# Fewer single-block groups at the start: first MLP groups re-paired, with the early tensor, vector and store schedule rearranged to match

A Trainium2 kernel in raw Bass, reviewed for correctness before it was run.

## The reference

~~~python
import numpy as np
import jax
import jax.numpy as jnp
def _softmax(x, axis=-1):
    return jax.nn.softmax(x, axis=axis)
def _gelu(x):
    return jax.nn.gelu(x, approximate=True)
def _silu(x):
    return jax.nn.silu(x)
def _sigmoid(x):
    return jax.nn.sigmoid(x)
def _layernorm(x, axis=-1, eps=1e-05):
    m = jnp.mean(x, axis=axis, keepdims=True)
    v = jnp.var(x, axis=axis, keepdims=True)
    return (x - m) / jnp.sqrt(v + eps)
def _scatter_add(tgt, idx, src, axis=0):
    return tgt.at[idx].add(src)
def _segment_sum(src, seg, n):
    return jax.ops.segment_sum(src, seg, n)
kernel_name = 'mk_gnn_preln_d1_gnn_r8_a14c38'
def setup_inputs(seed: int=0):
    np.random.seed(seed)
    _w = jnp.asarray
    def _rec_inputs():
        import jax
        import jax.numpy as jnp
        _gk = jax.random.key(seed)
        x = -0.000202 + 1 * jax.random.normal(jax.random.fold_in(_gk, 1), (6250, 128), jnp.float32)
        _s = jax.random.randint(jax.random.fold_in(_gk, 2), (50000,), 0, 6250, jnp.int32)
        _d = jax.random.randint(jax.random.fold_in(_gk, 3), (50000,), 0, 6250, jnp.int32)
        _loop = jnp.arange(6250, dtype=jnp.int32)
        src = jnp.concatenate([_s, _d, _loop])
        dst = jnp.concatenate([_d, _s, _loop])
        _o = jnp.argsort(dst, stable=True)
        src = src[_o]
        dst = dst[_o]
        edge_attr_128 = -8.16379e-05 + 0.999858 * jax.random.normal(jax.random.fold_in(_gk, 12), (106250, 128), jnp.float32)
        return (x, src, dst, edge_attr_128)
    x, src, dst, edge_attr_128 = _rec_inputs()
    def _L0_gnn_setup():
        import jax, jax.numpy as jnp
        import numpy as np
        N_NODES = 6250
        N_EDGES = 100000
        F_X = 128
        F_E = 128
        HIDDEN = 512
        F_OUT = 128
        key = jax.random.key(seed)
        k1, k2, k3, k4, k5, k6 = jax.random.split(key, 6)
        nodes = jax.random.normal(k1, (N_NODES, F_X), dtype=jnp.float32)
        edge_attr = jax.random.normal(k2, (N_EDGES, F_E), dtype=jnp.float32)
        senders = jax.random.randint(k3, (N_EDGES,), 0, N_NODES, dtype=jnp.int32)
        receivers = jax.random.randint(k4, (N_EDGES,), 0, N_NODES, dtype=jnp.int32)
        W1 = jax.random.normal(k5, (F_E + F_X, HIDDEN), dtype=jnp.float32) * (1.0 / np.sqrt(F_E + F_X))
        b1 = jnp.zeros((HIDDEN,), dtype=jnp.float32)
        W2 = jax.random.normal(k6, (HIDDEN, F_OUT), dtype=jnp.float32) * (1.0 / np.sqrt(HIDDEN))
        b2 = jnp.zeros((F_OUT,), dtype=jnp.float32)
        return {'nodes': nodes, 'edge_attr': edge_attr, 'senders': senders, 'receivers': receivers, 'W1': W1, 'b1': b1, 'W2': W2, 'b2': b2}
    _L0_gnn_all = _L0_gnn_setup()
    _L0_gnn_in = {k: v for k, v in _L0_gnn_all.items() if k in ('W1', 'b1', 'W2', 'b2')}
    del _L0_gnn_all
    return {'x': x, 'src': src, 'dst': dst, 'edge_attr_128': edge_attr_128, 'L0_gnn_W1': _L0_gnn_in['W1'], 'L0_gnn_b1': _L0_gnn_in['b1'], 'L0_gnn_W2': _L0_gnn_in['W2'], 'L0_gnn_b2': _L0_gnn_in['b2']}
def reference(x, src, dst, edge_attr_128, L0_gnn_W1, L0_gnn_b1, L0_gnn_W2, L0_gnn_b2):
    import jax
    import jax.numpy as jnp
    def _L0_gnn_ref(nodes, edge_attr, senders, receivers, W1, b1, W2, b2):
        import jax, jax.numpy as jnp
        import numpy as np
        N_NODES = 6250
        N_EDGES = 100000
        F_X = 128
        F_E = 128
        HIDDEN = 512
        F_OUT = 128
        agg = jax.ops.segment_sum(edge_attr, receivers, num_segments=N_NODES)
        x = jnp.concatenate([agg, nodes], axis=1)
        h = jax.nn.relu(x @ W1 + b1)
        return h @ W2 + b2
    h = jnp.maximum(_layernorm(x, axis=-1), 0.0)
    x = x + _L0_gnn_ref(h, edge_attr_128, src, dst, L0_gnn_W1, L0_gnn_b1, L0_gnn_W2, L0_gnn_b2)
    return x
_drawn_inputs = setup_inputs
def setup_inputs(seed=0):
    import zlib
    import numpy as np
    out = dict(_drawn_inputs(seed))
    spreads = {'L0_gnn_b1': (0.0, 0.1), 'L0_gnn_b2': (0.0, 0.1)}
    factors = {}
    for name, (base, spread) in spreads.items():
        noise = np.random.default_rng([zlib.crc32(name.encode()), seed]).standard_normal(out[name].shape)
        drawn = base * np.exp(spread * noise) if base else spread * noise
        out[name] = jnp.asarray(drawn.astype(out[name].dtype))
    for name, factor in factors.items():
        out[name] = (out[name] * factor).astype(out[name].dtype)
    return out
~~~

## The kernel before

This version passed the check below.

Parts that the change does not touch are left out, as marked.

~~~python
from contextlib import ExitStack
import concourse.bass as bass
from concourse import mybir
P = 128
F32 = mybir.dt.float32
F32R = mybir.dt.float32r
I32 = mybir.dt.int32
ALU = mybir.AluOpType
ACT = mybir.ActivationFunctionType
AX_X = mybir.AxisListType.X
G = 3
CHUNK = P * G
W = 32
TILES = 4
ROUND = TILES * CHUNK
RING = 8
HOTS = 8
BLOCK = 2 * P
SLACK = 3 * CHUNK
WIDE = 512
CLEARS = 8
def graph_layer(nc, x, dst, edge_attr, W1, b1, W2, b2, out):
    N, F = x.shape
    E = edge_attr.shape[0]
    H = W1.shape[1]
    HT = H // P
    MEAN = E // N
    FULL = E // CHUNK
    REST = E - FULL * CHUNK
    GR = 7
    KREST = REST // GR
    NR = FULL // TILES
    NROUNDS = NR + 1
    NB = -(-N // BLOCK)
    NLAST = N - (NB - 1) * BLOCK
    NWIDE = -(-(N + W) // WIDE)
    CC = FULL - 2 * P
    assert F == P and H == HT * P and HT == 4 and E == MEAN * N
    assert FULL % TILES == 0 and REST == KREST * GR and 0 < KREST <= P and 0 < CC <= P
    assert NLAST % 2 == 0 and NB % 2 == 1
    def rounds_by(b):
        if b >= NB - 1:
            return NROUNDS
        need = MEAN * BLOCK * (b + 1) + SLACK
        return min(-(-need // ROUND), NR)
    for b in range(NB - 1):
        assert ROUND * rounds_by(b) - SLACK >= MEAN * BLOCK * (b + 1) or rounds_by(b) == NROUNDS
    ROUNDS = [list(range(rounds_by(b - 1) if b else 0, rounds_by(b))) for b in range(NB)]
    assert max(len(r) for r in ROUNDS) <= 4
    def chunks_of(r):
        return [FULL] if r == NR else list(range(r * TILES, (r + 1) * TILES))
    def chunks_by(b):
        return min(rounds_by(b) * TILES, FULL) + (rounds_by(b) == NROUNDS)
    def width(b):
        return NLAST // 2 if isinstance(b, int) and b == NB - 1 else P
    ONES = 3
    NS = (NB + ONES) // 2
    assert (NB - ONES) % 2 == 0
    def blocks_of(s):
        if isinstance(s, int) and s < ONES:
            return [s]
        return [s * 2 - ONES, s * 2 - ONES + 1]
    def start_of(s):
        return s * BLOCK if isinstance(s, int) and s < ONES else s * (2 * BLOCK) - ONES * BLOCK
    def group_of(b):
        return b if b < ONES else (b + ONES) // 2
    def group1(k):
        b = k - 1
        return group_of(b) if b >= 0 and blocks_of(group_of(b))[-1] == b else None
    def group2(k):
        return group1(k - 1)
    EARLY = ONES
    FLAG = 19
    assert group1(FLAG) is not None and group2(FLAG) is None
    def cols_of(s):
        return sum(2 * width(b) for b in blocks_of(s))
    def alone(s):
        return isinstance(s, int) and s < ONES
    def place(b):
        first = BLOCK if b >= ONES and (b - ONES) % 2 else 0
        return slice(first, first + 2 * width(b))
    with ExitStack() as ctx:
        def sb(name, shape, dt=F32):
            return ctx.enter_context(nc.sbuf_tensor(name, shape, dt))
        def sem(name):
            return ctx.enter_context(nc.semaphore(name))
# ... lines 87 to 113 left out
        agg_lo = sb("agg_lo", [P, 2 * BLOCK], F32R)
        w2 = sb("w2", [P, HT, F])
        b1_row = sb("b1_row", [HT, P])
        b1_col = sb("b1_col", [P, HT])
        b2_all = sb("b2_all", [P, F])
        negmean = sb("negmean", [P, 2, 2])
# ... lines 120 to 125 left out
        xn = sb("xn", [P, 2, 2, F])
        hidden = sb("hidden", [P, HT, 2 * BLOCK])
        outrow = sb("outrow", [P, 2, 2 * F])
        early = hidden[:, :, :].rearrange("p t n -> p (t n)").bitcast(I32)
# ... lines 130 to 141 left out
        bank = [ctx.enter_context(nc.psum_tensor(f"bank{i}", [P, 512], F32)) for i in range(8)]
# ... lines 143 to 150 left out
        misc_ps = bank[5][:, 384:512]
        b1_ps = hid_ps[3][:, 0:HT]
        b2_ps = hid_ps[3][:, P:2 * P]
        def rows_of(s):
            if alone(s):
                return outrow[:, s % 2:s % 2 + 1, :]
            return outrow_2 if isinstance(s, int) and (s - ONES) % 2 == 0 else outrow[:, :, :]
        def hidden_of(s, t):
            if alone(s):
# ... lines 160 to 196 left out
        residual_ready = sem("residual_ready")
        b1_ready = sem("b1_ready")
        ones_ready = sem("ones_ready")
        b2_spread = sem("b2_spread")
        b2_ready = sem("b2_ready")
        w1_hi_ready = sem("w1_hi_ready")
        w1_ready = sem("w1_ready")
# ... lines 204 to 208 left out
        hidden_summed = sem("hidden_summed")
        hidden_ready = sem("hidden_ready")
        out_summed = sem("out_summed")
        out_added = sem("out_added")
        last_summed = sem("last_summed")
        last_added = sem("last_added")
        over_read = sem("over_read")
        stored_one = [sem(f"stored_one{i}") for i in range(2)]
        stored_pair = [sem(f"stored_pair{i}") for i in range(2)]
        stored_last = sem("stored_last")
# ... lines 219 to 237 left out
        def _(sp):
            def load(r):
                if r >= RING:
                    sp.wait_ge(round_summed, r - RING + 1)
                slot = r % RING
                if r == NR:
                    sp.dma_start(edges[0:KREST, slot, 0:GR * F], rest_v).then_inc(edges_landed[slot], 16)
                else:
                    sp.dma_start(edges[:, slot, :].rearrange("p (t n) -> p t n", t=TILES),
                                 rounds_v[:, r, :, :]).then_inc(edges_landed[slot], 16)
            def load_x(b):
                if b - 3 >= 4:
                    sp.wait_ge(x_landed[b % 4], 16 * ((b - 3) // 4))
                sp.dma_start(xs[:, b, :], x_v[:, b, :]).then_inc(x_landed[b % 4], 16)
            def load_w1(half):
                sp.dma_start(w1[:, half, :], W1[half * P:(half + 1) * P, :]).then_inc(w1_landed[half], 16)
            def store(n, s):
                sp.wait_ge(out_added, n + 1)
                bs, rows = blocks_of(s), rows_of(s)
                first_pass = isinstance(n, int) and n < NS
                if isinstance(s, int) and s == NS - 1:
                    done = stored_last if first_pass else stored
                    sp.dma_start(out_v[:, bs[0], :], rows[:, 0, :]).then_inc(done, 16)
                    sp.wait_ge(last_added, 1 if first_pass else 2)
                    sp.dma_start(out_last_v, rows[0:width(NB - 1), 1, :]).then_inc(done, 16)
                elif len(bs) == 1:
                    done = stored_one[s % 2] if first_pass else stored
                    sp.dma_start(out_v[:, s, :], rows[:, 0, :]).then_inc(done, 16)
                else:
                    done = stored_pair[(s - ONES) % 2] if first_pass else stored
                    sp.dma_start(out_v[:, bass.ds(bs[0], 2), :], rows).then_inc(done, 16)
            sp.dma_start(dstA[:, :], dst[0:P * CHUNK].rearrange("(c e) -> c e", e=CHUNK)).then_inc(dst_landed[0], 16)
            load(0)
            load_w1(1)
            sp.dma_start(xs[:, 1:3, :], x_v[:, 1:3, :]).then_inc(x_next_landed, 16)
            for r in range(1, 4):
                load(r)
# ... lines 275 to 278 left out
            load(6)
            sp.dma_start(w2[:, :, :], W2.rearrange("(t p) f -> p t f", p=P)).then_inc(w2_landed, 16)
            load(7)
            for k in range(NB):
                if k + 4 < NB - 1:
                    load_x(k + 4)
                if k + 4 == NB - 1:
                    sp.dma_start(xs[0:NLAST // 2, NB - 1, :], x_last_v).then_inc(x_last_landed, 16)
                early = k <= EARLY + 1
                if early and group2(k - 1) is not None:
                    store(group2(k - 1), group2(k - 1))
                for r in ROUNDS[k]:
                    if r + RING < NROUNDS:
                        load(r + RING)
                if not early and group2(k - 1) is not None:
                    store(group2(k - 1), group2(k - 1))
            store(NS - 2, NS - 2)
            sp.wait_ge(flag_ready, 1)
            again = sp.value_load(flag[0:1, 0:1], min_val=0, max_val=1)
            store(NS - 1, NS - 1)
            for i in range(2):
                sp.wait_ge(stored_one[i], 16 * ((ONES + 1 - i) // 2))
                sp.wait_ge(stored_pair[i], 16 * ((NS - 1 - ONES + 1 - i) // 2))
            sp.wait_ge(stored_last, 32)
            with sp.If(again > 0):
                with sp.Fori(0, FULL) as c:
                    sp.wait_ge(wide_summed, c * NWIDE + 1)
                    sp.dma_start(edges[:, 0:1, 0:G * F], chunks_v[:, bass.ds(c, 1), :]).then_inc(wide_landed, 16)
                sp.wait_ge(wide_summed, FULL * NWIDE + 1)
                sp.dma_start(edges[0:KREST, 0, 0:GR * F], rest_v).then_inc(wide_landed, 16)
                for s in range(ONES):
                    store(NS + s, s)
                with sp.Fori(ONES, NS - 1) as s:
                    store(NS + s, s)
                store(2 * NS - 1, NS - 1)
                sp.wait_ge(stored, 16 * (NS + 1))
        @block.gpsimd
        def _(pool):
            def spread(b):
                w, par = width(b), b % 2
                pool.wait_ge(stats_ready, b + 1)
                if b >= 2:
                    pool.wait_ge(xn_ready, b - 1)
                nc.gpsimd.tensor_scalar(var[0:w, par, :], meanvar[0:w, par, :, 1], 1e-5, None,
                                        ALU.add).then_inc(var_ready, 1)
                nc.gpsimd.tensor_scalar(negmean[0:w, par, :], meanvar[0:w, par, :, 0], -1.0, None,
                                        ALU.mult).then_inc(var_ready, 1)
                pool.wait_ge(var_ready, 2 * b + 2)
# ... lines 327 to 341 left out
            n = NWIDE * WIDE // CLEARS
            def clear(first, last):
                for i in range(first, last):
                    nc.gpsimd.memset(aggT[:, i * n:(i + 1) * n], 0.0).then_inc(agg_cleared, 1)
            clear(0, 2)
# ... lines 347 to 353 left out
        def _(act):
# ... lines 355 to 382 left out
            def round_agg(b, added, halves, n):
                act.wait_ge(agg_added, added)
                if not (isinstance(n, int) and n == 0):
                    act.wait_ge(hidden_summed, n * HT)
                nc.scalar.activation(agg_hi[:, halves].rearrange("f (j p) -> f j p", j=2),
                                     aggT[:, bass.ds(b * BLOCK, halves.stop - halves.start)
                                          ].rearrange("f (p j) -> f j p", j=2), ACT.Copy).then_inc(agg_hi_ready, 1)
            def relu(n, s):
                cols = cols_of(s)
                for t in range(HT):
                    act.wait_ge(hidden_summed, n * HT + t + 1)
                    if t == 0 and not (isinstance(n, int) and n == 0):
                        act.wait_ge(out_summed, n)
                    nc.scalar.activation(hidden[:, t, 0:cols], hidden_of(s, t), ACT.Relu,
                                         bias=b1_col[:, t:t + 1]).then_inc(hidden_ready, 1)
            def round_w1(half):
                act.wait_ge(w1_landed[half], 16)
# ... lines 400 to 407 left out
            act.wait_ge(b2_spread, 1)
            nc.scalar.activation(b1_col[:, :], b1_ps, ACT.Copy).then_inc(b1_ready, 1)
            nc.scalar.activation(b2_all[:, :], b2_ps, ACT.Copy).then_inc(b2_ready, 1)
            copy_sums(0)
            round_w1(0)
            normalise(2)
            act.wait_ge(b1_ready, 1)
            for k in range(1, NB):
                early = k <= EARLY
                if k >= 3:
                    h_out(k)
                if not early:
                    copy_sums(k)
                round_agg(k - 1, chunks_by(k - 1), place(k - 1), group_of(k - 1))
                if group1(k) is not None:
                    relu(group1(k), group1(k))
                if k == 1:
# ... lines 425 to 433 left out
            with act.If(again > 0):
                act.wait_ge(wide_added, FULL * NWIDE + NWIDE + 1)
                def again_group(n, s):
                    if not (isinstance(n, int) and n == NS):
                        act.wait_ge(stored, 16 * (n - NS))
                    for i, b in enumerate(blocks_of(s)):
                        round_agg(b, FULL + 1, slice(i * BLOCK, i * BLOCK + 2 * width(b)), n)
                    relu(n, s)
                for s in range(ONES):
                    again_group(NS + s, s)
                with act.Fori(ONES, NS - 1) as s:
                    again_group(NS + s, s)
                again_group(2 * NS - 1, NS - 1)
        @block.vector
        def _(dve):
# ... lines 449 to 466 left out
            def stats(b):
                w, par = width(b), b % 2
                if b == 0:
                    dve.wait_ge(x_first_landed, 16)
                elif b < 3:
                    dve.wait_ge(x_next_landed, 16)
                elif b == NB - 1:
                    dve.wait_ge(x_last_landed, 16)
                else:
# ... lines 476 to 484 left out
            def add_b2(b):
                w = width(b)
                dve.wait_ge(xn_ready, b + 1)
                if b == 0:
                    dve.wait_ge(b2_ready, 1)
                r = xs[0:w, b, :].rearrange("p (j f) -> p j f", j=2)
                nc.vector.tensor_tensor(r, r, b2_all[0:w, :].unsqueeze(1).to_broadcast([w, 2, F]),
# ... lines 492 to 496 left out
                nc.vector.tensor_tensor(hT_lo[:, cols], tr_ps[:, 0:2 * w], hT_hi[:, cols].bitcast(F32),
                                        ALU.subtract).then_inc(hT_lo_ready, 1)
            def rest_of_agg(n, b, halves):
                dve.wait_ge(agg_hi_ready, n + 1)
                split = lambda t: t.rearrange("f (j p) -> f j p", j=2)
                nc.vector.tensor_tensor(split(agg_lo[:, halves]),
                                        aggT[:, bass.ds(b * BLOCK, halves.stop - halves.start)
                                             ].rearrange("f (p j) -> f j p", j=2),
                                        split(agg_hi[:, halves].bitcast(F32)), ALU.subtract).then_inc(agg_lo_ready, 1)
            def finish(n, s):
                bs = blocks_of(s)
                dve.wait_ge(out_summed, n + 1)
                if isinstance(n, int):
                    dve.wait_ge(residual_ready, min(bs[-1] + 1, NB))
                    if len(bs) == 1 and 2 <= n < ONES:
                        dve.wait_ge(stored_one[n % 2], 16 * (n // 2))
                    if n == ONES + 1:
                        dve.wait_ge(stored_one[0], 16 * ((ONES + 1) // 2))
                        dve.wait_ge(stored_one[1], 16 * (ONES // 2))
                    if ONES + 2 <= n < NS:
                        dve.wait_ge(stored_pair[(n - ONES) % 2], 16 * ((n - ONES) // 2))
                rows = rows_of(s)
                if isinstance(s, int) and s == NS - 1:
                    w = width(bs[1])
                    nc.vector.tensor_tensor(rows[:, 0, :], out_ps[:, 0:2 * F], xs[:, bs[0], :],
                                            ALU.add).then_inc(out_added, 1)
                    dve.wait_ge(last_summed, 1 if n < NS else 2)
                    nc.vector.tensor_tensor(rows[0:w, 1, :], last_ps[0:w, 0:2 * F], xs[0:w, bs[1], :],
                                            ALU.add).then_inc(last_added, 1)
                    return
                if len(bs) == 1:
                    ins = nc.vector.tensor_tensor(rows[:, 0, :], out_ps[:, 0:2 * F], xs[:, s, :], ALU.add)
                else:
                    ins = nc.vector.tensor_tensor(rows, out_ps[:, :].rearrange("p (b f) -> p b f", b=2),
                                                  xs[:, bass.ds(bs[0], 2), :], ALU.add)
                ins.then_inc(out_added, 1)
            def load_bases(k):
                first, last = (chunks_by(k - 1) if k else 0), chunks_by(k)
                _, bases = nc.values_load_multi_w_load_instructions(
                    base_tab[0:1, first:last], engines=[dve.engine], min_val=0, max_val=N - 1,
                    skip_runtime_bounds_check_because="clamped when written")
                return bases
            def add_sums(k, bases):
                first, last = (chunks_by(k - 1) if k else 0), chunks_by(k)
                dve.wait_ge(sums_turned, k + 1)
                if k:
                    dve.wait_ge(agg_added, first)
                order = list(range(first, last, 2)) + list(range(first + 1, last, 2))
                for n, c in enumerate(order):
                    if c == first + 1:
                        dve.wait_ge(agg_added, first + n)
                    win = aggT[:, bass.ds(bases[c - first], W)]
                    at = (c - first) * W
                    nc.vector.tensor_tensor(win, turn_ps[:, at:at + W], win, ALU.add).then_inc(agg_added, 1)
            def relative(i, d, col, rel):
                dve.wait_ge(dst_landed[i], 16)
                link(nc.vector.tensor_copy(col[:, 0:1], d[:, 0:1]))
                nc.vector.tensor_scalar(rel[:, :], d[:, :], col[:, 0:1], None, ALU.subtract).then_inc(rel_ready, 1)
            def turned_ab(i, done, first=0, last=P):
                nc.vector.tensor_copy(
                    relT[:, i * P + first:i * P + last, :].rearrange("p c g -> p g c"),
                    rel_ps[i][:, 0:G * P].rearrange("p (g c) -> p g c", c=P)[:, :, first:last]).then_inc(done, 1)
            def turned_cd(done):
                nc.vector.tensor_copy(relT[:, 2 * P:FULL, :].rearrange("p c g -> p g c"),
# ... lines 561 to 570 left out
            def overrun_limit(col, lim):
                if lim is None:
                    link(nc.vector.tensor_scalar(col[:, 3:4], col[:, 0:1], float(-MEAN), float(FULL * CHUNK - SLACK),
                                                 ALU.mult, ALU.add))
# ... lines 575 to 598 left out
            relative(3, dstD, colD, relD)
            rest_of_h(1)
            dve.wait_ge(rel_turned, 2)
            turned_ab(1, rel_copied)
            stats(2)
            dve.wait_ge(rel_copied, 2)
            build(4)
            dve.wait_ge(bases_ready, 1)
            bases = load_bases(0)
            for k in range(1, NB):
                if k == 1:
                    dve.wait_ge(agg_cleared, CLEARS)
                add_sums(k - 1, bases)
                if k == 1:
                    rest_of_w1(0)
                if k >= 3:
                    rest_of_h(k)
                rest_of_agg(k - 1, k - 1, place(k - 1))
                if 2 <= k <= EARLY:
                    finish(group2(k), group2(k))
                if k == 1:
                    build(5)
                    build(6)
                    dve.wait_ge(rel_turned, 3)
                    dve.wait_ge(bases_turned, 2)
                    turned_cd(rel_copied)
                    nc.vector.tensor_scalar(base_tab[:, P:FULL], row_ps[0:1, P:FULL], 0.0, float(N - 1), ALU.max,
                                            ALU.min).then_inc(bases_ready, 1)
                    nc.vector.tensor_scalar(base_tab[:, FULL:FULL + 1], colD[:, 0:1], 0.0, float(N - 1), ALU.max,
                                            ALU.min).then_inc(bases_ready, 1)
                    dve.wait_ge(rel_copied, 5)
                    build(7)
                    build(8)
                elif k == 2:
                    build(9)
                if 2 <= k < NB - 1:
                    for r in ROUNDS[k + 1]:
                        build(r)
                if k + 2 < NB:
                    stats(k + 2)
                add_b2(k - 1)
                if k == 6:
                    overrun_top(colA, relA)
                if k == 7:
                    overrun_low(colA, relA)
                if k == 8:
                    dve.wait_ge(limit_ready, 1)
                    overrun_limit(colA, limit[:, 0:1])
                if k == 9:
                    overrun_top(colB, relB)
                if k == 10:
                    overrun_low(colB, relB)
# ... lines 651 to 661 left out
                if k == 16:
                    overrun_limit(colD, None)
                if k == 17:
                    apart = w1[0:1, 0, 0:FULL - 1]
                    link(nc.vector.tensor_tensor(apart, base_tab[:, 2:FULL + 1], base_tab[:, 0:FULL - 1],
                                                 ALU.subtract))
                    link(nc.vector.tensor_reduce(over[:, 2:3], apart, AX_X, ALU.min))
                    link(nc.vector.tensor_scalar(over[:, 2:3], over[:, 2:3], -1.0, float(W), ALU.mult, ALU.add))
                if k == FLAG:
                    dve.wait_ge(overrun_turned, 1)
                    nc.vector.tensor_reduce(over[:, 0:1], row_ps[0:1, 0:FULL], AX_X, ALU.max).then_inc(over_read, 1)
                    dve.wait_ge(overrun_ready, 4)
                    link(nc.vector.tensor_copy(over[:, 1:2], colD[:, 5:6]))
                    dve.wait_ge(over_read, 1)
                    link(nc.vector.tensor_reduce(colD[:, 6:7], over[:, :], AX_X, ALU.max))
                    nc.vector.tensor_scalar(flag[:, :], colD[:, 6:7], 0.0, None, ALU.is_gt).then_inc(flag_ready, 1)
                if k == 1:
                    rest_of_h(2)
                    dve.wait_ge(bases_ready, 3)
                bases = load_bases(k)
                if k > EARLY and group2(k) is not None:
                    finish(group2(k), group2(k))
            add_sums(NB - 1, bases)
            rest_of_agg(NB - 1, NB - 1, place(NB - 1))
            add_b2(NB - 1)
            finish(NS - 1, NS - 1)
            dve.wait_ge(flag_ready, 1)
            again = dve.value_load(flag[0:1, 0:1], min_val=0, max_val=1)
            with dve.If(again > 0):
                dve.wait_ge(round_summed, NROUNDS)
                for col, rel in ((colA, relA), (colB, relB), (colC, relC), (colD, relD)):
                    nc.vector.tensor_scalar(rel[:, :], rel[:, :], col[:, 0:1], None, ALU.add).then_inc(wide_rel_ready, 1)
                for j in range(NWIDE):
                    nc.vector.memset(wide_base[:, j:j + 1], float(j * WIDE)).then_inc(wide_rel_ready, 1)
                dve.wait_ge(agg_hi_ready, NB)
                nc.vector.memset(aggT[:, :], 0.0).then_inc(wide_added, 1)
                dve.wait_ge(wide_turned, 1)
                turned_ab(0, wide_copied)
                turned_ab(1, wide_copied)
# ... lines 701 to 703 left out
                def wide(c, of, p, g):
                    with dve.Fori(0, NWIDE) as j:
                        n = c * NWIDE + j
                        dve.wait_ge(wide_added, n + 1)
                        nc.vector.tensor_scalar(wide_dst[0:p, 0:g], of, wide_base[0:p, bass.ds(j, 1)], None,
                                                ALU.subtract).then_inc(wide_dst_ready, 1)
                        dve.wait_ge(wide_dst_ready, n + 1)
# ... lines 711 to 721 left out
                def again_group(n, s):
                    for i, b in enumerate(blocks_of(s)):
                        rest_of_agg(NB + b, b, slice(i * BLOCK, i * BLOCK + 2 * width(b)))
                    finish(n, s)
                for s in range(ONES):
                    again_group(NS + s, s)
                with dve.Fori(ONES, NS - 1) as s:
                    again_group(NS + s, s)
                again_group(2 * NS - 1, NS - 1)
        @block.tensor
        def _(pe):
# ... lines 733 to 744 left out
            def turn_columns_bc(i):
                nc.tensor.transpose(row_ps[0:1, P:2 * P], colB[:, i:i + 1], ident[:, :])
                return nc.tensor.transpose(row_ps[0:1, 2 * P:FULL], colC[:, i:i + 1], ident[0:CC, 0:CC])
            def sum_rounds(k, first=0, last=4):
                if k >= 1 and first == 0:
                    pe.wait_ge(sums_copied, k)
                for i, r in list(enumerate(ROUNDS[k]))[first:last]:
                    slot, hots = r % RING, r % HOTS
                    cols = slice(i * F, (i + 1) * F)
# ... lines 754 to 767 left out
                    ins.then_inc(round_summed, 1)
            def turn_sums(k):
                pe.wait_ge(sums_copied, k + 1)
                if k >= 1:
                    pe.wait_ge(agg_added, chunks_by(k - 1))
                rows = W if k == NB - 1 else P
                for i in range(len(ROUNDS[k])):
                    ins = nc.tensor.transpose(turn_ps[:, i * F:i * F + rows], sums[0:rows, k % 2, i * F:(i + 1) * F],
                                              ident[0:rows, 0:rows])
                ins.then_inc(sums_turned, 1)
            def turn_x(b):
                w, par = width(b), b % 2
                pe.wait_ge(xn_ready, b + 1)
                if b >= 1:
                    pe.wait_ge(hT_lo_ready, b)
                for j in range(2):
                    ins = nc.tensor.transpose(tr_ps[:, j * w:(j + 1) * w], xn[0:w, par, j, :], ident[0:w, 0:w])
                ins.then_inc(h_turned, 1)
            def layer1_h(n, s, first=0, last=HT):
                here = bass.ds(start_of(s), cols_of(s))
                if isinstance(n, int) and n == 2:
                    pe.wait_ge(hidden_ready, HT)
                elif not isinstance(n, int) or n > 2:
                    pe.wait_ge(hidden_ready, n * HT)
                if isinstance(n, int) and n < NS:
                    pe.wait_ge(hT_lo_ready, blocks_of(s)[-1] + 1)
                for t in range(first, last):
                    to = slice(t * P, (t + 1) * P)
                    opens = t % 2 == 0 or not alone(s)
                    products = ((w1_hi, hT_hi), (w1_hi, hT_lo), (w1_lo, hT_hi))
                    for i, (wt, v) in enumerate(products):
                        nc.tensor.matmul(hidden_of(s, t), wt[:, 1, to], v[:, here], start=(opens and i == 0), stop=False)
            def layer1_agg(n, s, done):
                cols = cols_of(s)
                pe.wait_ge(agg_lo_ready, done)
                for t in range(HT):
                    to = slice(t * P, (t + 1) * P)
                    closes = t % 2 == 1 or not alone(s)
                    products = ((w1_hi, agg_hi), (w1_hi, agg_lo), (w1_lo, agg_hi))
                    for i, (wt, v) in enumerate(products):
                        ins = nc.tensor.matmul(hidden_of(s, t), wt[:, 0, to], v[:, 0:cols], start=False,
                                               stop=(closes and i == 2))
                    if closes:
                        ins.then_inc(hidden_summed, 2 if alone(s) else 1)
            def layer2(n, s):
                if not (isinstance(n, int) and n == 0):
                    pe.wait_ge(out_added, n)
                ends = isinstance(s, int) and s == NS - 1
                at = 0
                for i, b in enumerate(blocks_of(s)):
                    w = width(b)
                    o = last_ps if ends and i else out_ps[:, 2 * i * F:2 * (i + 1) * F]
                    if ends and i and n >= NS:
                        pe.wait_ge(last_added, 1)
                    for j in range(2):
                        for t in range(HT):
                            if i == 0 and j == 0:
                                pe.wait_ge(hidden_ready, n * HT + t + 1)
                            ins = nc.tensor.matmul(o[0:w, j * F:(j + 1) * F], hidden[:, t, at:at + w], w2[:, t, :],
                                                   start=(t == 0), stop=(t == HT - 1))
                        at += w
                    if ends and i == 0:
# ... lines 830 to 839 left out
            idle(3, hid_ps[3])
            sum_rounds(0, 0, 1)
            pe.wait_ge(rel_ready, 2)
            turn_ab(1, relB).then_inc(rel_turned, 1)
            idle(2, hid_ps[3])
            turn_x(0)
            idle(8, hid_ps[3])
            sum_rounds(0, 1, 2)
            pe.wait_ge(w1_ready, 1)
            layer1_h(0, 0)
            turn_x(1)
            sum_rounds(0, 2, 3)
            pe.wait_ge(b1_landed, 16)
            pe.wait_ge(bases_ready, 1)
            nc.tensor.transpose(b1_ps, b1_row[:, :], ident[0:HT, 0:HT])
            pe.wait_ge(b2_landed, 16)
            pe.wait_ge(ones_ready, 1)
            nc.tensor.matmul(b2_ps, ones, b2_row, start=True, stop=True).then_inc(b2_spread, 1)
            pe.wait_ge(rel_ready, 4)
            turn_cd().then_inc(rel_turned, 1)
            turn_columns_bc(0).then_inc(bases_turned, 1)
            sum_rounds(0, 3, 4)
            pe.wait_ge(rel_copied, 2)
            layer1_h(1, 1, 0, 2)
            pe.wait_ge(rel_copied, 3)
            turn_sums(0)
            pe.wait_ge(b1_ready, 1)
            pe.wait_ge(b2_ready, 1)
            layer1_h(1, 1, 2, 4)
            for k in range(1, NB):
                one, two = group1(k), group2(k)
                if k == 2:
                    pe.wait_ge(w2_landed, 16)
                    pe.wait_ge(rel_copied, 5)
                    pe.wait_ge(bases_ready, 2)
                if k == FLAG + 1:
                    pe.wait_ge(over_read, 1)
                if k == 1:
                    sum_rounds(1, 0, 1)
                    idle(6, tr_ps)
                    pe.wait_ge(w1_ready, 2)
                    layer1_agg(0, 0, 1)
                    sum_rounds(1, 1, 2)
                    turn_x(2)
                    sum_rounds(1, 2, 4)
                    layer1_h(2, 2)
                    turn_sums(1)
                elif k <= EARLY:
                    layer2(two, two)
                    sum_rounds(k, 0, 2)
                    layer1_agg(one, one, blocks_of(one)[-1] + 1)
                    sum_rounds(k, 2, 4)
                    turn_x(k + 1)
                    turn_sums(k)
                else:
                    sum_rounds(k)
                    if two is not None:
                        layer2(two, two)
                    if one is not None:
                        layer1_h(one, one)
                    turn_sums(k)
                    if k + 1 < NB:
                        turn_x(k + 1)
                    if one is not None:
                        layer1_agg(one, one, blocks_of(one)[-1] + 1)
                if k == FLAG:
                    pe.wait_ge(overrun_ready, 4)
                    pe.wait_ge(out_added, group1(FLAG))
                    turn_column_a(5)
                    turn_columns_bc(5).then_inc(overrun_turned, 1)
            layer1_h(NS - 1, NS - 1)
            layer1_agg(NS - 1, NS - 1, NB)
            layer2(NS - 1, NS - 1)
            pe.wait_ge(flag_ready, 1)
            again = pe.value_load(flag[0:1, 0:1], min_val=0, max_val=1)
            with pe.If(again > 0):
# ... lines 916 to 935 left out
                def again_group(n, s):
                    layer1_h(n, s)
                    layer1_agg(n, s, NB + blocks_of(s)[-1] + 1)
                    layer2(n, s)
                for s in range(ONES):
                    again_group(NS + s, s)
                with pe.Fori(ONES, NS - 1) as s:
                    again_group(NS + s, s)
                again_group(2 * NS - 1, NS - 1)
_INS = ["x", "dst", "edge_attr_128", "L0_gnn_W1", "L0_gnn_b1", "L0_gnn_W2", "L0_gnn_b2"]
def kernel(**inputs):
# ... lines 947 to 952 left out
    for name in _INS:
        a = _np.ascontiguousarray(inputs[name])
        arrays[f"in_{name}"] = a
        args.append(nc.dram_tensor(f"in_{name}", a.shape, _mybir.dt.from_np(a.dtype), kind="ExternalInput").ap())
    out = nc.dram_tensor("out_rows", inputs["x"].shape, F32, kind="ExternalOutput").ap()
# ... lines 958 to 961 left out
~~~

## The change

The node MLP runs over groups of 256-node blocks, and the first three blocks used to be groups of one block so that output work could start early. This version keeps only block 0 alone and pairs blocks 1 and 2, so the early layer-1 products also run at 512 columns and there is one group fewer. The trips k=2 and k=3 on the tensor engine get their own order. The one-hot build of round 9 moves a trip earlier, and the store bookkeeping shrinks to one single-block store.

~~~diff
--- before.py
+++ after.py
@@ -52,9 +52,9 @@
     def chunks_by(b):
         return min(rounds_by(b) * TILES, FULL) + (rounds_by(b) == NROUNDS)
     def width(b):
         return NLAST // 2 if isinstance(b, int) and b == NB - 1 else P
-    ONES = 3
+    ONES = 1
     NS = (NB + ONES) // 2
     assert (NB - ONES) % 2 == 0
     def blocks_of(s):
         if isinstance(s, int) and s < ONES:
@@ -296,10 +296,10 @@
             sp.wait_ge(flag_ready, 1)
             again = sp.value_load(flag[0:1, 0:1], min_val=0, max_val=1)
             store(NS - 1, NS - 1)
             for i in range(2):
-                sp.wait_ge(stored_one[i], 16 * ((ONES + 1 - i) // 2))
                 sp.wait_ge(stored_pair[i], 16 * ((NS - 1 - ONES + 1 - i) // 2))
+            sp.wait_ge(stored_one[0], 16)
             sp.wait_ge(stored_last, 32)
             with sp.If(again > 0):
                 with sp.Fori(0, FULL) as c:
                     sp.wait_ge(wide_summed, c * NWIDE + 1)
@@ -511,9 +511,8 @@
                     if len(bs) == 1 and 2 <= n < ONES:
                         dve.wait_ge(stored_one[n % 2], 16 * (n // 2))
                     if n == ONES + 1:
                         dve.wait_ge(stored_one[0], 16 * ((ONES + 1) // 2))
-                        dve.wait_ge(stored_one[1], 16 * (ONES // 2))
                     if ONES + 2 <= n < NS:
                         dve.wait_ge(stored_pair[(n - ONES) % 2], 16 * ((n - ONES) // 2))
                 rows = rows_of(s)
                 if isinstance(s, int) and s == NS - 1:
@@ -613,9 +612,9 @@
                     rest_of_w1(0)
                 if k >= 3:
                     rest_of_h(k)
                 rest_of_agg(k - 1, k - 1, place(k - 1))
-                if 2 <= k <= EARLY:
+                if k == 2:
                     finish(group2(k), group2(k))
                 if k == 1:
                     build(5)
                     build(6)
@@ -628,9 +627,8 @@
                                             ALU.min).then_inc(bases_ready, 1)
                     dve.wait_ge(rel_copied, 5)
                     build(7)
                     build(8)
-                elif k == 2:
                     build(9)
                 if 2 <= k < NB - 1:
                     for r in ROUNDS[k + 1]:
                         build(r)
@@ -678,9 +676,9 @@
                 if k == 1:
                     rest_of_h(2)
                     dve.wait_ge(bases_ready, 3)
                 bases = load_bases(k)
-                if k > EARLY and group2(k) is not None:
+                if k > 2 and group2(k) is not None:
                     finish(group2(k), group2(k))
             add_sums(NB - 1, bases)
             rest_of_agg(NB - 1, NB - 1, place(NB - 1))
             add_b2(NB - 1)
@@ -782,17 +780,15 @@
                     pe.wait_ge(hT_lo_ready, b)
                 for j in range(2):
                     ins = nc.tensor.transpose(tr_ps[:, j * w:(j + 1) * w], xn[0:w, par, j, :], ident[0:w, 0:w])
                 ins.then_inc(h_turned, 1)
-            def layer1_h(n, s, first=0, last=HT):
+            def layer1_h(n, s):
                 here = bass.ds(start_of(s), cols_of(s))
-                if isinstance(n, int) and n == 2:
-                    pe.wait_ge(hidden_ready, HT)
-                elif not isinstance(n, int) or n > 2:
+                if not isinstance(n, int) or n >= 1:
                     pe.wait_ge(hidden_ready, n * HT)
                 if isinstance(n, int) and n < NS:
                     pe.wait_ge(hT_lo_ready, blocks_of(s)[-1] + 1)
-                for t in range(first, last):
+                for t in range(HT):
                     to = slice(t * P, (t + 1) * P)
                     opens = t % 2 == 0 or not alone(s)
                     products = ((w1_hi, hT_hi), (w1_hi, hT_lo), (w1_lo, hT_hi))
                     for i, (wt, v) in enumerate(products):
@@ -859,14 +855,10 @@
             turn_cd().then_inc(rel_turned, 1)
             turn_columns_bc(0).then_inc(bases_turned, 1)
             sum_rounds(0, 3, 4)
             pe.wait_ge(rel_copied, 2)
-            layer1_h(1, 1, 0, 2)
             pe.wait_ge(rel_copied, 3)
             turn_sums(0)
-            pe.wait_ge(b1_ready, 1)
-            pe.wait_ge(b2_ready, 1)
-            layer1_h(1, 1, 2, 4)
             for k in range(1, NB):
                 one, two = group1(k), group2(k)
                 if k == 2:
                     pe.wait_ge(w2_landed, 16)
@@ -881,17 +873,22 @@
                     layer1_agg(0, 0, 1)
                     sum_rounds(1, 1, 2)
                     turn_x(2)
                     sum_rounds(1, 2, 4)
-                    layer1_h(2, 2)
                     turn_sums(1)
-                elif k <= EARLY:
-                    layer2(two, two)
-                    sum_rounds(k, 0, 2)
-                    layer1_agg(one, one, blocks_of(one)[-1] + 1)
-                    sum_rounds(k, 2, 4)
-                    turn_x(k + 1)
-                    turn_sums(k)
+                elif k == 2:
+                    layer2(0, 0)
+                    sum_rounds(2)
+                    turn_x(3)
+                    pe.wait_ge(b1_ready, 1)
+                    pe.wait_ge(b2_ready, 1)
+                    layer1_h(1, 1)
+                    turn_sums(2)
+                elif k == 3:
+                    sum_rounds(3)
+                    turn_x(4)
+                    layer1_agg(1, 1, 3)
+                    turn_sums(3)
                 else:
                     sum_rounds(k)
                     if two is not None:
                         layer2(two, two)
~~~

## The check

The check is the build for the chip, then a run in the instruction-level simulator with its race detector on. The run must end, and the outputs must be finite and agree with the reference within bounds. The ways it can end:

A. it passes
B. a data race: two accesses to the same memory (SBUF, PSUM or DRAM) that nothing orders, a PSUM bank conflict among them
C. a semaphore race: a wait that different increments can meet, or an increment or clear that is not ordered with a wait and can change what the wait sees
D. deadlock or hang: instructions wait on each other for ever, whether the build finds the cycle, the simulator stops, or the run times out
E. NaN or inf turns up in an output or on the way
F. wrong values: finite, but they differ from the reference by more than the check allows
G. a read of memory that was never written or still holds another tile's data, or an access out of bounds
H. the build refuses the kernel: no space, an operand or instruction that the hardware rules do not allow, or a check of the builder such as low-precision accumulation
I. the chip stops the program with an error

## The review, before the run

**Numbers.** NB=25, ONES=1, NS=13. Groups are [0], [1,2], …, [23,24]. `group1(k)` is (k-1)/2 for odd k and None for even k. `group2` lands on even k. FLAG=19 gives group 9 and None, so both asserts hold. ROUNDS begins [0-3], [4-6], [7-9], [10-12], [13,14].

**Deadlock, k=2.** ACT now runs `copy_sums(2)` before `round_agg(1)`, so it needs rounds 7, 8 and 9 summed. DVE's `rest_of_agg(1)` waits on that `round_agg`. A `build(9)` left in DVE trip 2 would follow `rest_of_agg` and close a cycle. It now sits in trip 1, and its hot slot belonged to round 1, already summed. `layer2(0, 0)` needs `rel_copied` 5, `bases_ready` 2 and relu(0), all from trip 1. `turn_x(3)` and `layer1_h(1, 1)` need `hT_lo_ready` 3, from `rest_of_h(2)` at the end of DVE trip 1.

**Deadlock, k=3.** `turn_x(4)` needs `hT_lo_ready` 4. DVE gives it after `add_sums(2)`, whose `sums_turned` 3 comes from PE trip 2. `layer1_agg(1, 1, 3)` needs `rest_of_agg(2)`, which needs ACT's `copy_sums(3)` and `round_agg(2)`. Rounds 10-12 are summed before `turn_x(4)`. No cycle.

**Hidden PSUM banks.** Group 1 now opens all four. Group 0's reads are closed by `pe.wait_ge(hidden_ready, n * HT)` = 4. The bias transpose and the bias matmul in `hid_ps[3]` are closed by the moved `b1_ready` and `b2_ready` waits. The relative-index transposes are closed by `rel_copied` 5. Every pair bank opens with its own start.

**agg_hi and agg_lo.** `place(1)` is the lower half and `place(2)` the upper. Both round_aggs wait `hidden_summed` 4, and group 0 adds 2+2. `agg_lo` follows through `agg_hi_ready`.

**hidden.** relu(1) writes 512 columns at k=3, earlier than before, and waits `out_summed` 1. The aliased `early` area holds start-up data. The visible chain, `rel_ready` through PE to `hidden_summed`, orders the index reads ahead of it. The exact aliases are not shown.

**Output rows.** finish(2) reuses `outrow` after `stored_one[0]` 16. finish(3) waits `stored_pair[0]` 16, and finish(12) waits `stored_pair[1]` 80, for groups 2, 4, 6, 8 and 10. finish(1) is the first use of `outrow_2`, now at k=4 instead of k=6. Its alias is not shown; the free half of `w1` would fit and is consumed before the loop.

**Store counts.** The final waits are 6×16 and 5×16 for the eleven pairs, 16 for the single and 32 for the last. They match the stores issued. SP's store(0) moves behind the k=3 loads, and nothing before finish(2) at k=6 needs it.

**FLAG.** `out_added` must reach 9, and groups 0-8 are finished by k=18. layer2(9) waits `over_read` at k=20.

**Rerun branch.** Group indices, `stored` 16*(NS+1) and `hidden_ready` 52 are consistent with 13 groups.

**Least trusted place.** The removed pre-loop `layer1_h(1, 1, 0, 2)` also waited `hT_lo_ready` 2. That directly ordered `idle(6, tr_ps)` at k=1 after DVE's `rest_of_h(1)` had read `tr_ps`. The order now comes indirectly. PE still waits `rel_copied` 3; the third increment appears to be `turned_ab(1, rel_copied)`, which follows `rest_of_h(1)` on DVE. `sum_rounds(1, 0, 1)` also needs `build(4)`, later still. ACT's read of `tr_ps` is behind DVE's wait for the high part.

This holds if a later DVE completion covers earlier DVE reads. The Trainium skill's PSUM page calls the Vector queue strict FIFO. The kernel appears to rely on such coverage already: `xn_ready` and `stats_ready` rise once per block, though each block holds two rows per partition. A detector without that rule would report a race here.

**Numerics.** Products and accumulation order within a column do not change.

Chances: A 82%, B 9%, C 1%, D 3%, E 0.5%, F 2%, G 1%, H 1%, I 0.5%.

Forecast: A

## The result

The version passed the check. It also gave the right result on a Trainium2 chip.

## An earlier try

An earlier version of this change deadlocked:

~~~text
DeadlockException: Deadlock detected!
simulate(): machine quiescent with 41 timeline(s) still parked — deadlock:
  core 0 I-1355: parked on SemWait { wait: SyncWait { sync_type: semaphore, id: 156, ant_name: Some("agg_hi_ready"), wait_mode: sem_ge_imm, wait_value: Some(2), wait_reg: None }, receive_overhead_ns: 7 }
  core 0 I-1357: parked on DeviceAcquire { device: Engine { engine: DVE, component: WAIT_STAGE }, role: OTHER, parts: DeviceParts { mask: 65535, mode: 0 } }
  core 0 I-371: parked on SemWait { wait: SyncWait { sync_type: semaphore, id: 144, ant_name: Some("stats_ready"), wait_mode: sem_ge_imm, wait_value: Some(5), wait_reg: None }, receive_overhead_ns: 8 }
  core 0 I-4125: parked on DeviceAcquire { device: Engine { engine: PE, component: WAIT_STAGE }, role: OTHER, parts: DeviceParts { mask: 65535, mode: 0 } }
  core 0 I-4125: parked on SemWait { wait: SyncWait { sync_type: semaphore, id: 138, ant_name: Some("onehot_ready"), wait_mode: sem_ge_imm, wait_value: Some(10), wait_reg: None }, receive_overhead_ns: 29 }
  core 0 I-4126: parked on DeviceAcquire { device: Engine { engine: PE, component: WAIT_STAGE }, role: OTHER, parts: DeviceParts { mask: 65535, mode: 0 } }
[cut]
~~~

From that version to this one:

~~~diff
--- before.py
+++ after.py
@@ -622,19 +622,18 @@
                     dve.wait_ge(bases_turned, 2)
                     turned_cd(rel_copied)
                     nc.vector.tensor_scalar(base_tab[:, P:FULL], row_ps[0:1, P:FULL], 0.0, float(N - 1), ALU.max,
                                             ALU.min).then_inc(bases_ready, 1)
                     nc.vector.tensor_scalar(base_tab[:, FULL:FULL + 1], colD[:, 0:1], 0.0, float(N - 1), ALU.max,
                                             ALU.min).then_inc(bases_ready, 1)
                     dve.wait_ge(rel_copied, 5)
                     build(7)
                     build(8)
-                elif k == 2:
                     build(9)
                 if 2 <= k < NB - 1:
                     for r in ROUNDS[k + 1]:
                         build(r)
                 if k + 2 < NB:
                     stats(k + 2)
                 add_b2(k - 1)
                 if k == 6:
                     overrun_top(colA, relA)
~~~

## Which parts matter

Each of these was run through the same check:

- the change without its part at lines 300 to 515 (from `sp.wait_ge(stored_one[i], 16 * ((ONES + 1 - i) // 2))`) of the kernel before: passed the check
- the change without its part at lines 786 to 794 (from `def layer1_h(n, s, first=0, last=HT):`) of the kernel before: passed the check

## Why

**The trip that decided it: k=2.** The rounds per trip are [0-3], [4-6], [7-9], [10-12] and so on, so `sum_rounds(2)` needs the one-hot tiles of rounds 7, 8 and 9. `EARLY = ONES` is now 1, so in ACT trip 2 `if not early: copy_sums(k)` stands before `round_agg(k - 1, ...)`. With ONES = 3 trip 2 counted as early and did not take that branch.

The earlier try kept `build(9)` under `elif k == 2:`. In DVE trip 2, `rest_of_agg(1, ...)` stands ahead of `build(9)`. The report shows a waiter on `agg_hi_ready` for value 2, which is `rest_of_agg` with n = 1, and a PE waiter on `onehot_ready` for value 10.

The holders follow from code order. DVE waits for ACT's `round_agg(1)`, which stands behind `copy_sums(2)`. That needs PE's round 9, which waits for `build(9)`, which stands behind the waiting DVE instruction. The body of `copy_sums` and the cut part of the report are not printed, so ACT's link is inferred. The waiter on `stats_ready` 5 fits `spread(4)`; its `stats(4)` also stands behind that `rest_of_agg`, so it is a bystander.

Between the two versions only the `elif k == 2:` line goes, which puts `build(9)` in trip 1. Its hot slot (9 % 8 = 1) last served round 1, summed before the loop. From trip 2 on, `for r in ROUNDS[k + 1]: build(r)` already keeps builds one trip ahead of their use.

**Trip k=3.** `layer1_agg(1, 1, 3)` waits for `rest_of_agg(2)` in DVE trip 3. That needs ACT's `copy_sums(3)` and `round_agg(2)`. PE has issued `sum_rounds(3)` earlier in the same trip, and rounds 10 to 12 were built in DVE trip 2.

**Hidden PSUM banks.** Group 1 must not open banks that ACT's `relu(0)` still reads. The run without the `layer1_h` edit passed. In that form n = 1 has no `hidden_ready` wait, and n = 2 waits only for 4. `layer2(0, 0)` stands before `layer1_h(1, 1)` on PE and waits `hidden_ready` up to `n * HT + t + 1` = 4. Likewise `layer2(1, 1)` in trip 4 waits to 8 before `layer1_h(2, 2)` in trip 5. So layer 2 of the preceding group already orders the banks, and the edited wait is a direct guard that this schedule does not need. Moving `layer1_h(1, 1)` ahead of `layer2(0, 0)` without such a guard would take this order away. What would be left is indirect: for one, `turn_sums(1)` waits `sums_copied` 2, and ACT's `copy_sums(1)` appears to stand after `relu(0)`, in lines not printed (not run).

**agg_hi and agg_lo.** `round_agg(1)` waits `hidden_summed` 1 * 4. Group 0 raises it by 2 twice, so its matmuls are done. `agg_lo` is covered because `rest_of_agg` follows `agg_hi_ready`.

**Store bookkeeping.** The run without those edits passed, and arithmetic shows why. With ONES = 1 the old waits on `stored_one[1]` are 16 * ((1 + 1 - 1) // 2) = 0 and 16 * (1 // 2) = 0. The old wait on `stored_one[0]` is 16, the same as the new one.

**Not settled.** `idle(6, tr_ps)` lost a direct `hT_lo_ready` 2 in front of it. `sum_rounds(1, 0, 1)` still precedes it, and round 4's tile comes from `build(4)`, after `rest_of_h(1)` on DVE. The passing run shows no race reported, but not which wait carried the order. Dropping the moved `b1_ready` and `b2_ready` waits was not run; `relu(0)` follows those copies on ACT, so they may be redundant too. Which other waits in the tail of the schedule are needed was not run either.

## On a chip

The version also gave the right result on a Trainium2 chip, so nothing is known to differ there. The Trainium skill's page "PSUM — Partial Sum Buffer" says the hardware does not arbitrate two engines on one bank and quadrant, so the indirect order on `tr_ps` must hold at every timing, and one good chip run does not prove that. This rests on that page and the code.

## The review in hindsight

The forecast was right. The deciding step was "A `build(9)` left in DVE trip 2 would follow `rest_of_agg` and close a cycle. It now sits in trip 1". It saw that ACT's `copy_sums(2)` now stands ahead of `round_agg(1)`, which comes from `EARLY` falling to 1, and the earlier try deadlocked on that arrangement, with waiters on `agg_hi_ready` 2 and `onehot_ready` 10.

One step named a guard that is real but redundant: "Group 0's reads are closed by `pe.wait_ge(hidden_ready, n * HT)` = 4." The check passes without that edit, because `layer2(0, 0)`, earlier on PE, already waits `hidden_ready` up to 4. The quoted wait does order those reads, so the step was right, but the order does not depend on that line alone.

The review's least trusted place, `idle(6, tr_ps)`, was traced to waits that still stand in front of it. No race was reported, which agrees with the review, though the part about `rel_copied` 3 leans on which increment is the third and stays unconfirmed.

## What to carry to other kernels

When a constant that selects a schedule changes, list every branch it flips on every engine, and check for each trip that what one engine waits for does not depend, through another engine, on an instruction that stands behind that same wait. Check where each producer, such as a one-hot build, stands relative to the waits that depend on it, and whether its buffer slot is free at that point; one build left behind was enough to deadlock the earlier try. Before crediting a wait with an order, look for an earlier wait on the same engine that already reaches the same count, and put the numbers into the formula, since a wait for 0 orders nothing.
